# A change to a kernel

A Trainium2 kernel in raw Bass. Each change is traced through the code before it is run; then its result is given, and at the end why.

## The inputs

From the reference program:

~~~python
kernel_name = 'mk_flamingo_gated_d2_seqx_r8_b98d10'
~~~

The reference program's inputs, by name, type and shape:

~~~text
x: float32 [32, 128, 128]
ctx_1024: float32 [32, 128, 128]
g_xattn: float32 [2]
g_ffn: float32 [2]
L0_xattn_Wq: float32 [128, 128]
L0_xattn_bq: float32 [128]
L0_xattn_Wk: float32 [128, 128]
L0_xattn_bk: float32 [128]
L0_xattn_Wv: float32 [128, 128]
L0_xattn_bv: float32 [128]
L0_xattn_Wo: float32 [128, 128]
L0_xattn_bo: float32 [128]
L0_ffn_ln_scale: float32 [128]
L0_ffn_ln_bias: float32 [128]
L0_ffn_attn_w: float32 [128, 128]
L0_ffn_attn_b: float32 [128]
L0_ffn_gate_w: float32 [8, 128]
L0_ffn_w1: float32 [8, 128, 512]
L0_ffn_b1: float32 [8, 512]
L0_ffn_w2: float32 [8, 512, 128]
L0_ffn_b2: float32 [8, 128]
L0_ffn_next_w: float32 [128, 128]
L0_ffn_next_b: float32 [128]
L1_xattn_Wq: float32 [128, 1024]
L1_xattn_Wk: float32 [128, 1024]
L1_xattn_Wv: float32 [128, 1024]
L1_xattn_Wo: float32 [1024, 128]
L1_xattn_bo: float32 [128]
L1_ffn_router_w: float32 [8, 128]
L1_ffn_gate_w: float32 [8, 352, 128]
L1_ffn_up_w: float32 [8, 352, 128]
L1_ffn_down_w: float32 [8, 128, 352]
~~~

## The kernel

This version passes the check below. Parts that the changes do not touch are left out, as marked.

~~~python
from contextlib import ExitStack
import numpy as np
import concourse.bass as bass
from concourse import mybir
ALU = mybir.AluOpType
ACT = mybir.ActivationFunctionType
F32 = mybir.dt.float32
F16 = mybir.dt.float16
BF16 = mybir.dt.bfloat16
I32 = mybir.dt.int32
AX = mybir.AxisListType
P = 128
B = 32
PAIRS = B // 2
H = 16
D0 = P // H
G = 32
HD1 = 64
E = 8
H0 = 4
I1 = 352
CHUNKS = ((0, 128), (128, 128), (256, 96))
EPS = 1e-5
TILES = B + E - 1
AHEAD = 8
TILES_STEP = 3
LISTED = TILES + 2 * TILES_STEP
REGION = B * P + P
# ... lines 29 to 33 left out
ROW = P + 4
def both_products(nc, out, pairs, start=True, stop=True):
    last = None
    for n, (lhsT, rhs) in enumerate(pairs):
        last = nc.tensor.matmul(out, lhsT, rhs, start=start and n == 0, stop=stop and n == len(pairs) - 1,
                                skip_group_check=True)
    return last
class Setup:
    pass
def prepare(nc, ctx, normed, raw, A, k):
    def sb(name, shape, dt=F32):
        return ctx.enter_context(nc.sbuf_tensor(name, shape, dt))
    k.x_sb = sb("x_sb", [P, B + AHEAD, ROW])
# ... lines 47 to 49 left out
    k.ident = sb("ident", [P, P])
    k.gates = sb("gates", [P, 4])
    k.tg = sb("tg", [P, 4])
# ... lines 53 to 69 left out
    k.w_hi = sb("w_hi", [P, SPLIT], F16)
    k.w_lo = sb("w_lo", [P, SPLIT], F16)
    gate, up, wqk = slice(0, E * I1), slice(E * I1, 2 * E * I1), slice(2 * E * I1, SPLIT)
    k.gate_hi, k.gate_lo = (t[:, gate].rearrange("p (e i) -> p e i", e=E) for t in (k.w_hi, k.w_lo))
    k.up_hi, k.up_lo = (t[:, up].rearrange("p (e i) -> p e i", e=E) for t in (k.w_hi, k.w_lo))
    k.wqk_hi, k.wqk_lo = (t[:, wqk].rearrange("p (w t n) -> p w t n", w=2, n=P) for t in (k.w_hi, k.w_lo))
    k.downT = sb("downT", [P, 3, E, P])
    k.routerT = sb("routerT", [P, E])
    k.tile_expert = sb("tile_expert", [1, TILES // TILES_STEP], I32)
    k.tile_row = sb("tile_row", [1, LISTED], I32)
    k.empty_row = sb("empty_row", [P, ROW])
    k.expert_rows = nc.dram_tensor("expert_rows", (E * REGION + (LISTED - B) * P, ROW), F32, kind="Internal").ap()
    k.rows_cleared = ctx.enter_context(nc.semaphore("rows_cleared"))
    k.x_landed = ctx.enter_context(nc.semaphore("x_landed"))
    k.ffn0_landed = ctx.enter_context(nc.semaphore("ffn0_landed"))
    k.norms = Norms(nc, normed, k)
    k.pick_strip = k.norms.xn[:, 1, 1].rearrange("p u n -> p (u n)").bitcast(BF16).rearrange("p (j n) -> p j n", j=4)
    k.w_raw = raw.enter_context(nc.sbuf_tensor("w_raw", [P, SPLIT], F32))
    k.wvT = raw.enter_context(nc.sbuf_tensor("wvT", [P, H // 2, P], F32))
# ... lines 89 to 94 stand in the diff
            return tmp.enter_context(nc.sbuf_tensor(name, shape, dt))
        def sem(name):
            return tmp.enter_context(nc.semaphore(name))
        small = tb("small", [P, 6, P])
        numbers = tb("numbers", [P, B], I32)
        router = tb("router", [E, P])
        router_c = tb("router_c", [E, P])
        router_bn = tb("router_bn", [E, 8])
        banks = [tmp.enter_context(nc.psum_tensor(f"setup_bank{n}", [P, 512], F32)) for n in range(7)]
        names = "small_landed g_landed tg_ready zeroed const_ready moved_ready split_hi numbered centred".split()
        small_landed, g_landed, tg_ready, zeroed, const_ready, moved_ready, split_hi, numbered, centred = map(sem, names)
        with nc.Block() as block:
            @block.sync
            def _(sp):
                for g, name in enumerate(("g_xattn", "g_ffn")):
                    sp.dma_start(k.gates[:, 2 * g:2 * g + 2], on_all(A[name])).then_inc(g_landed, 16)
                for n, name in enumerate(("L0_xattn_Wq", "L0_xattn_Wk", "L0_xattn_Wv", "L0_xattn_Wo",
                                          "L0_ffn_attn_w", "L0_ffn_next_w")):
                    sp.dma_start(small[:, n, :], A[name]).then_inc(small_landed, 16)
                sp.dma_start(router[:, :], A["L1_ffn_router_w"]).then_inc(small_landed, 16)
                load_tokens(sp, A, k, 0, k.x_landed)
                for n, name in enumerate(("L0_xattn_bq", "L0_xattn_bk")):
                    sp.dma_start(k.bias0[:, n:n + 1], column(A[name])).then_inc(k.x_landed, 16)
                sp.dma_start(k.bv0[:, :], on_all(A["L0_xattn_bv"])).then_inc(k.x_landed, 16)
                for n, name in enumerate(("L0_xattn_bo", "L1_xattn_bo")):
                    sp.dma_start(k.bo[:, n, :], on_all(A[name])).then_inc(k.x_landed, 16)
                sp.wait_ge(zeroed, 8)
                sp.dma_start(k.expert_rows[E * REGION:, :].rearrange("(j p) w -> p j w", p=P),
                             k.empty_row[:, :].rearrange("p (a w) -> p a w", a=1).broadcast_to([P, LISTED - B, ROW])).then_inc(k.rows_cleared, 16)
            @block.gpsimd
            def _(pool):
                nc.gpsimd.memset(k.ident[:, :], 0.0).then_inc(const_ready, 1)
                nc.gpsimd.iota(numbers[:, :], pattern=[[P, B]], base=0, channel_multiplier=1).then_inc(numbered, 1)
# ... lines 128 to 130 left out
                pool.wait_ge(zeroed, 2)
# ... lines 132 to 148 left out
            def _(act):
                act.wait_ge(g_landed, 32)
                nc.scalar.activation(k.tg[:, :], k.gates[:, :], ACT.Tanh).then_inc(tg_ready, 1)
            @block.tensor
            def _(pe):
                pe.wait_ge(const_ready, 2)
                pe.wait_ge(small_landed, 16 * 7)
                for n in range(6):
                    nc.tensor.transpose(banks[n][:, 0:P], small[:, n, :], k.ident[:, :]).then_inc(moved_ready, 1)
                pe.wait_ge(centred, 3)
                nc.tensor.transpose(banks[6][:, 0:E], router_c[:, :], k.ident[0:E, 0:E]).then_inc(moved_ready, 1)
            @block.vector
            def _(dve):
# ... lines 162 to 181 left out
                for n in range(3):
                    dve.wait_ge(split_hi, n + 1)
                    nc.vector.tensor_tensor(k.w0T_lo[:, n, :], banks[n][:, 0:P], k.w0T_hi[:, n, :], ALU.subtract).then_inc(split_hi, 1)
                dve.wait_ge(moved_ready, 7)
                dve.wait_ge(tg_ready, 1)
                nc.vector.tensor_scalar(k.wo0[:, :], banks[3][:, 0:P], k.tg[:, 0:1], None, ALU.mult).then_inc(split_hi, 1)
# ... lines 188 to 191 left out
                dve.wait_ge(zeroed, 9)
def keep_awake(nc, k, bank, count):
    for n in range(count):
        nc.tensor.matmul(bank[:, :], k.pick_half[:, 0, :], k.pick_half[:, 0:4, :].rearrange("p h n -> p (h n)"), start=True, stop=True)
# ... lines 196 to 202 left out
def load_tokens(sp, A, k, n, landed):
    some = slice(n * (B // LOADS), (n + 1) * (B // LOADS))
    sp.dma_start(k.x_sb[:, some, 0:P], A["x"][some].rearrange("b t d -> t b d")).then_inc(landed, 16)
    sp.dma_start(k.ctx_sb[:, some, :], A["ctx_1024"][:, some]).then_inc(landed, 16)
def load_weights(nc, sp, A, k):
    ffn0 = 0
    at = 0
    for name, width in (("L1_ffn_gate_w", E * I1), ("L1_ffn_up_w", E * I1), ("L1_xattn_Wq", H * HD1), ("L1_xattn_Wk", H * HD1)):
        sp.dma_start(k.w_raw[:, at:at + width], A[name]).then_inc(k.split_landed, 16)
        at += width
    for t, name in ((k.wvT, "L1_xattn_Wv"), (k.wo1, "L1_xattn_Wo")):
        sp.dma_start(t[:, :, :], A[name].rearrange("(j p) n -> p j n", p=P)).then_inc(k.late_landed, 16)
    for n, name in enumerate(("L0_ffn_ln_scale", "L0_ffn_ln_bias", "L0_ffn_attn_b", "L0_ffn_next_b")):
        sp.dma_start(k.ffn_cols[:, n:n + 1], column(A[name])).then_inc(k.ffn0_landed, 16)
        ffn0 += 16
    sp.dma_start(k.w1[:, :, :], A["L0_ffn_w1"].rearrange("e d h -> d e h")).then_inc(k.ffn0_landed, 16)
    sp.dma_start(k.w2[:, :, :, :].rearrange("p e c n -> p (e c) n"),
                 A["L0_ffn_w2"].rearrange("e (c p) n -> p (e c) n", p=P)).then_inc(k.ffn0_landed, 16)
    with nc.allow_non_contiguous_dma(reason="small bias columns"):
        sp.dma_start(k.b1[:, :, :].rearrange("p e c -> p (e c)"),
# ... lines 223 to 228 stand in the diff
class Norms:
    def __init__(self, nc, ctx, k):
        def sb(name, shape):
            return ctx.enter_context(nc.sbuf_tensor("n_" + name, shape, F32))
        def sem(name):
            return ctx.enter_context(nc.semaphore("n_" + name))
        self.nc, self.k = nc, k
        self.carrier = sb("carrier", [P, 3])
        self.half = sb("half", [P, 2])
        self.bn = sb("bn", [P, 2, 2, 6])
        self.stats = sb("stats", [P, 2, 2, 2])
        self.var = sb("var", [P, 2, 2])
        self.rstd = sb("rstd", [P, 2, 2])
        self.xn = sb("xn", [P, 2, 2, 2, P])
        self.primed, self.bn_done, self.stats_ready, self.var_ready, self.rstd_ready, self.once_ready, self.twice_ready = map(
            sem, "primed bn_done stats_ready var_ready rstd_ready once_ready twice_ready".split())
    def x(self, n):
        return self.k.x_sb[:, bass.ds(n, 1), 0:P].rearrange("p a n -> p (a n)")
    def prime(self, dve):
        nc = self.nc
        nc.vector.memset(self.half[:, :], -0.5).then_inc(self.primed, 1)
        nc.vector.memset(self.carrier[:, 0:2], 0.0).then_inc(self.primed, 1)
        dve.wait_ge(self.primed, 2)
    def statistics(self, dve, g, w, s):
# ... lines 253 to 255 left out
        for u in range(2):
            nc.vector.bn_stats(self.bn[:, s, u, :], self.xn[:, w, 0, u, :] if s else self.x(2 * g + u)).then_inc(self.bn_done, 1)
        alone(nc, dve, self.carrier, self.bn_done, 4 * g + 2 * s + 2)
        for u in range(2):
            nc.vector.bn_aggr(self.stats[:, s, u, :], self.bn[:, s, u, :]).then_inc(self.stats_ready, 1)
        dve.wait_ge(self.stats_ready, 4 * g + 2 * s + 2)
        nc.vector.tensor_scalar(self.var[:, s, :], self.stats[:, s, :, 1], EPS, None, ALU.add).then_inc(self.var_ready, 1)
    def deviations(self, pool, g, s):
        pool.wait_ge(self.var_ready, 2 * g + s + 1)
        self.nc.gpsimd.tensor_tensor(self.rstd[:, s, :], self.var[:, s, :], self.half[:, :], ALU.pow).then_inc(self.rstd_ready, 1)
    def normalised(self, dve, g, w, s):
        dve.wait_ge(self.rstd_ready, 2 * g + s + 1)
        for u in range(2):
            self.nc.vector.tensor_scalar(self.xn[:, w, s, u, :], self.xn[:, w, 0, u, :] if s else self.x(2 * g + u),
                                         self.stats[:, s, u, 0:1], self.rstd[:, s, u:u + 1], ALU.subtract, ALU.mult)\
                .then_inc(self.twice_ready if s else self.once_ready, 1)
def prepare_second_layer(nc, k, norms):
    with ExitStack() as ctx:
        def sem(name):
            return ctx.enter_context(nc.semaphore("w_" + name))
# ... lines 276 to 281 left out
        with nc.Block() as block:
            @block.gpsimd
            def _(pool):
                pool.wait_ge(norms.primed, 2)
                for m in range(4):
                    norms.deviations(pool, m // 2, m % 2)
            @block.tensor
            def _(pe):
                pe.wait_ge(k.late_landed, 16 * 2)
                for u in range(2):
                    for t in range(4):
                        for half in range(2):
                            some = slice(HD1 * half, HD1 * half + HD1)
                            last = nc.tensor.matmul(banks[2 * u + half][:, t * P:t * P + P], k.wvT[some, 4 * u + t, :], k.wo1[some, 4 * u + t, :],
                                                    start=True, stop=True, tile_position=(HD1 * half, 0))
                    last.then_inc(folded, 1)
            @block.scalar
            def _(act):
                for n in range(4):
                    act.wait_ge(folded, n // 2 + 1)
                    nc.scalar.activation(k.M_hi[:, there(n), :], source(n), ACT.Identity, scale=k.tg[:, 1:2]).then_inc(M_hi_ready, 1)
            @block.vector
            def _(dve):
# ... lines 305 to 328 left out
def first_attention(nc, A, k):
# ... lines 330 to 332 left out
    LOOP = (1, 7)
    with ExitStack() as ctx:
        def sb(name, shape, dt=F32):
            return ctx.enter_context(nc.sbuf_tensor("l0_" + name, shape, dt))
        def sem(name):
            return ctx.enter_context(nc.semaphore("l0_" + name))
        carrier = sb("carrier", [P, 3])
        taker = sb("taker", [P, 2])
        bn = sb("bn", [P, 2, 6])
        stats = sb("stats", [P, 2, 2])
# ... lines 343 to 345 left out
        T_hi = sb("T_hi", [P, P], F16)
        T_lo = sb("T_lo", [P, P], F16)
# ... lines 348 to 358 left out
        a_bank, b_bank = ([ctx.enter_context(nc.psum_tensor(f"l0_{name}{n}", [P, 512], F32)) for n in range(2)] for name in ("a", "b"))
        front_bank, stack_bank, misc_bank, sum_bank = (
            ctx.enter_context(nc.psum_tensor(f"l0_{name}", [P, 512], F32)) for name in ("front", "stack_bank", "misc", "sum_bank"))
# ... lines 362 to 367 left out
        def row(t, n):
            return t[:, bass.ds(n, 1), 0:P].rearrange("p a n -> p (a n)")
        def every_step(engine, step):
            for n in range(FIRST, DEEP * LOOP[0]):
                step(n, n, lambda ahead, n=n: 0 <= n + ahead < B)
            with engine.Fori(*LOOP) as i:
                for s in range(DEEP):
                    step(DEEP * i + s, DEEP * LOOP[0] + s, lambda ahead: True)
            for n in range(DEEP * LOOP[1], LAST):
                step(n, n, lambda ahead, n=n: 0 <= n + ahead < B)
        with nc.Block() as block:
            @block.sync
            def _(sp):
                for n in range(1, LOADS):
                    load_tokens(sp, A, k, n, tokens_landed)
                k.ffn0_total = load_weights(nc, sp, A, k)
                for e in range(E):
                    sp.dma_start(k.expert_rows[e * REGION:(e + 1) * REGION, :].rearrange("(j p) w -> p j w", p=P),
                                 k.empty_row[:, :].rearrange("p (a w) -> p a w", a=1).broadcast_to([P, REGION // P, ROW])).then_inc(k.rows_cleared, 16)
            @block.vector
            def _(dve):
# ... lines 389 to 397 left out
                def statistics(n, s):
                    if s == B // LOADS:
                        dve.wait_ge(tokens_landed, TOKEN_LOADS)
                    if s >= 2:
                        dve.wait_ge(xn_ready, n - 1)
                    nc.vector.bn_stats(bn[:, s % 2, :], row(k.x_sb, n)).then_inc(bn_done, 1)
                    alone(nc, dve, carrier, bn_done, n + 1)
                    nc.vector.bn_aggr(stats[:, s % 2, :], bn[:, s % 2, :]).then_inc(stats_ready, 1)
                def transposed_lo(n):
                    dve.wait_ge(T_hi_ready, n + 1)
                    nc.vector.tensor_tensor(T_lo[:, :], front_bank[:, 0:P], T_hi[:, :], ALU.subtract).then_inc(T_lo_ready, 1)
# ... lines 409 to 442 left out
                def step(n, s, live):
# ... lines 444 to 469 left out
            def _(pool):
                pool.wait_ge(primed, 7)
                def step(n, s, live):
# ... lines 473 to 485 left out
                def split(c):
                    some = bass.ds(c * SPLIT_STEP, SPLIT_STEP)
                    nc.gpsimd.tensor_copy(k.w_hi[:, some], k.w_raw[:, some]).then_inc(w_hi_ready, 1)
                    pool.wait_ge(w_hi_ready, c + 1)
                    nc.gpsimd.tensor_tensor(k.w_lo[:, some], k.w_raw[:, some], k.w_hi[:, some], ALU.subtract)
# ... lines 491 to 502 left out
                def transposed_hi(n):
                    act.wait_ge(T_moved, n + 1)
                    nc.scalar.activation(T_hi[:, :], front_bank[:, 0:P], ACT.Copy).then_inc(T_hi_ready, 1)
# ... lines 506 to 538 left out
            def _(pe):
                def transpose(n, s):
                    pe.wait_ge(xn_ready, n + 1)
                    if s >= 1:
                        pe.wait_ge(qk_lo_ready, 2 * n)
                    if s >= 4:
                        pe.wait_ge(V_ready, n - 3)
                    nc.tensor.transpose(front_bank[:, 0:P], xn[:, s % 2, 0, :], k.ident[:, :]).then_inc(T_moved, 1)
# ... lines 547 to 589 left out
                def score_by_key(n, s, unit):
# ... lines 591 to 593 left out
                    for j in range(4):
                        for r in (2 * unit, 2 * unit + 1):
                            rows = slice(G * r, G * r + G)
                            nc.tensor.matmul(b_bank[r % 2][:, j * P:j * P + P], k.pick_strip[rows, j, :], neg_maxT[rows, :],
                                             start=j == 0, stop=False, tile_position=(G * r, 0), skip_group_check=True)
                    for j in range(4):
                        for r in (2 * unit, 2 * unit + 1):
                            rows = slice(G * r, G * r + G)
# ... lines 602 to 626 left out
                def step(n, s, live):
# ... lines 628 to 659 left out
def first_ffn(nc, A, k, norms):
    with ExitStack() as ctx:
        def sb(name, shape, dt=F32):
            return ctx.enter_context(nc.sbuf_tensor("f0_" + name, shape, dt))
        def sem(name):
            return ctx.enter_context(nc.semaphore("f0_" + name))
# ... lines 666 to 668 left out
        hid = sb("hid", [P, H0, 2 * P])
        eoT = sb("eoT", [P, 2 * P])
        outT = sb("outT", [P, 2 * P])
        t_bank, attn_bank, *hid_bank, eo_bank, next_bank = (
            ctx.enter_context(nc.psum_tensor(f"f0_bank{n}", [P, 512], F32)) for n in range(8))
# ... lines 674 to 677 left out
        with nc.Block() as block:
            @block.sync
            def _(sp):
                for c, (c0, rows) in enumerate(CHUNKS):
                    sp.dma_start(k.downT[0:rows, c, :, :].rearrange("p e n -> p (e n)"), A["L1_ffn_down_w"][c0:c0 + rows, :]).then_inc(k.down_landed, 16)
            @block.vector
            def _(dve):
# ... lines 685 to 721 left out
            def _(pool):
# ... lines 723 to 731 left out
            def _(act):
# ... lines 733 to 735 left out
                def hidden(g, e):
                    for c in range(H0):
                        act.wait_ge(hid_done, H0 * g + c + 1)
                        nc.scalar.activation(hid[:, c, :], hid_bank[c][:, 0:2 * P], ACT.Gelu, bias=k.b1[:, e, c:c + 1])\
                            .then_inc(hid_ready, 1)
# ... lines 741 to 750 left out
            def _(pe):
                pe.wait_ge(k.ffn0_landed, k.ffn0_total)
                def transpose(g, w):
                    pe.wait_ge(norms.twice_ready, 2 * g + 2)
                    for s in range(2):
                        for u in range(2):
                            last = nc.tensor.transpose(t_bank[:, (2 * s + u) * P:(2 * s + u + 1) * P], norms.xn[:, w, s, u, :], k.ident[:, :])
                    last.then_inc(T_moved, 1)
# ... lines 759 to 763 left out
                def first_product(g, e):
                    pe.wait_ge(xa_ready, g + 1)
                    for c in range(H0):
                        nc.tensor.matmul(hid_bank[c][:, 0:2 * P], k.w1[:, e, c * P:c * P + P], xaT[:, :],
                                         start=True, stop=True).then_inc(hid_done, 1)
# ... lines 769 to 788 left out
def second_attention(nc, k):
    Q = 4
    with ExitStack() as ctx:
        def sb(name, shape, dt=F32):
            return ctx.enter_context(nc.sbuf_tensor("l1_" + name, shape, dt))
        def sem(name):
            return ctx.enter_context(nc.semaphore("l1_" + name))
        carrier = sb("carrier", [P, 3])
        taker = sb("taker", [P, 8])
        bn = sb("bn", [P, 2, 6])
        stats = sb("stats", [P, 2, 2])
# ... lines 800 to 802 left out
        T_hi = sb("T_hi", [P, P], F16)
        T_lo = sb("T_lo", [P, P], F16)
# ... lines 805 to 813 left out
        rows = sb("rows", [P, 2, ROW])
# ... lines 815 to 819 left out
        first = sb("first", [P, 2])
        onehot = sb("onehot", [P, 2, E], BF16)
        before = sb("before", [P, P], BF16)
# ... lines 823 to 840 left out
        digits = sb("digits", [1, LISTED // TILES_STEP, TILES_STEP])
        code = sb("code", [1, LISTED // TILES_STEP])
        tz_bank, qk_bank = (ctx.enter_context(nc.psum_tensor(f"l1_{name}", [P, 512], F32)) for name in ("tz", "qk_bank"))
        a_bank, b_bank, pv_bank = (
            [ctx.enter_context(nc.psum_tensor(f"l1_{name}{n}", [P, 512], F32)) for n in range(2)]
            for name in ("a", "b", "pv"))
        names = ("primed bn_done stats_ready norm_step xn_ready bias_added T_moved T_hi_ready T_lo_ready qk_done qk_ready qk_hi_ready qk_lo_ready "
                 "z_done Z_ready scored max_ready maxT_moved maxT_ready shifted exp_done pv_done inv_ready "
                 "summed x_done consts ones_ready rowsT_moved rowsT_ready routed chosen chose ranked placing slots_ready scattered "
                 "tiling ends_ready").split()
        (primed, bn_done, stats_ready, norm_step, xn_ready, bias_added, T_moved, T_hi_ready, T_lo_ready, qk_done, qk_ready, qk_hi_ready, qk_lo_ready,
         z_done, Z_ready, scored, max_ready, maxT_moved, maxT_ready, shifted, exp_done, pv_done, inv_ready,
         summed, x_done, consts, ones_ready, rowsT_moved, rowsT_ready, routed, chosen, chose, ranked, placing, slots_ready, scattered,
         tiling, ends_ready) = map(sem, names)
        SIDE = 2 * (P + 1)
        HALVES = tuple(slice(HD1 * n, HD1 * n + HD1) for n in range(2))
# ... lines 857 to 862 stand in the diff
                    nc.vector.bn_stats(bn[:, w, :], row(k.x_sb, n)).then_inc(bn_done, 1)
                    alone(nc, dve, carrier, bn_done, n + 1)
                    nc.vector.bn_aggr(stats[:, w, :], bn[:, w, :]).then_inc(stats_ready, 1)
                nc.vector.memset(carrier[:, 0:2], 0.0).then_inc(primed, 1)
                nc.vector.memset(work[:, :, 2:3], -0.5).then_inc(primed, 1)
                nc.vector.memset(work[:, :, 3:4], EPS).then_inc(primed, 1)
                dve.wait_ge(primed, 3)
                statistics(0, 0)
                statistics(1, 1)
                nc.vector.memset(neg_max[:, :], 0.0).then_inc(primed, 1)
                nc.vector.memset(Z[:, :, :, P:P + 1], 1.0).then_inc(primed, 1)
                nc.vector.tensor_scalar(bias_row[:, :], k.bo[:, 1, :], k.tg[:, 1:2], None, ALU.mult).then_inc(primed, 1)
                nc.vector.memset(taker[:, :], 0.0).then_inc(summed, 4)
# ... lines 876 to 878 left out
                def transposed_lo(n):
                    dve.wait_ge(T_hi_ready, n + 1)
                    nc.vector.tensor_tensor(T_lo[:, :], tz_bank[:, 0:P], T_hi[:, :], ALU.subtract).then_inc(T_lo_ready, 1)
# ... lines 882 to 890 left out
                def sums(n, w, m):
# ... lines 892 to 897 left out
                    for h, total in enumerate((row(k.x_sb, n), acc[:, w, 0:P])):
                        j = 2 * m + h
                        if m == 0 and h == 1:
                            dve.wait_ge(x_done, n + 1)
                            nc.vector.tensor_scalar(total, O[:, h, 0:P], inv[:, j:j + 1], None, ALU.mult).then_inc(summed, 1)
# ... lines 903 to 967 left out
                def step(n, u, route=None, first=False):
# ... lines 969 to 1033 left out
                done = [0]
# ... lines 1035 to 1066 left out
            def _(pool):
# ... lines 1068 to 1074 left out
                def bias(n, column):
                    take(column, xn_ready, n + 1)
                    nc.gpsimd.tensor_tensor(row(k.x_sb, n), row(k.x_sb, n), bias_row[:, :], ALU.add).then_inc(bias_added, 1)
                def scatter(j):
                    take(1, slots_ready, j + 1)
                    for v in range(2):
                        nc.gpsimd.indirect_dma_start(k.expert_rows[:, :], bass.IndirectOffsetOnAxis(slot_i[:, v:v + 1], 0),
                                                     rows[:, v, :], None).then_inc(scattered, 16)
# ... lines 1083 to 1124 left out
            def _(act):
                act.wait_ge(primed, 6)
                nc.scalar.activation(carrier[:, 2:3], carrier[:, 0:1], ACT.Exp).then_inc(exp_done, 4)
                def transposed_hi(n):
                    act.wait_ge(T_moved, n + 1)
                    nc.scalar.activation(T_hi[:, :], tz_bank[:, 0:P], ACT.Copy).then_inc(T_hi_ready, 1)
# ... lines 1131 to 1138 left out
                def exponentials(n, u, half):
                    act.wait_ge(shifted, 2 * n + u + 1)
                    at = 2 * Q * u + Q * half
                    nc.scalar.activation(probs[:, at:at + Q, :].rearrange("p h n -> p (h n)"), b_bank[half][:, :], ACT.Exp,
                                         scale=float(HD1) ** -0.5).then_inc(exp_done, 1)
# ... lines 1144 to 1177 left out
            def _(pe):
                pe.wait_ge(primed, 6)
                def transpose(n, w, wait=True):
                    pe.wait_ge(xn_ready, n + 1)
                    if wait:
                        pe.wait_ge(Z_ready, Q * n - Q + 2)
                    nc.tensor.transpose(tz_bank[:, 0:P], xn[:, w, :], k.ident[:, :]).then_inc(T_moved, 1)
                def project(n, m, u, wait=True):
# ... lines 1186 to 1189 left out
                    hi, lo = ((row(k.cT_hi, n), row(k.cT_lo, n)) if m else (T_hi[:, :], T_lo[:, :]))
                    for t in range(Q):
                        w_hi, w_lo = (v[:, m, Q * u + t, :] for v in (k.wqk_hi, k.wqk_lo))
# ... lines 1193 to 1275 left out
                transpose(1, 1, wait=False)
                project(1, 0, 0)
                def step(n, u, route=None, first=False):
# ... lines 1279 to 1303 left out
                step(0, 0, first=True)
                step(1, 1)
                pe.wait_ge(consts, CONSTS)
                pe.wait_ge(ones_ready, 2)
                with pe.Fori(1, PAIRS) as i:
                    for u in range(2):
                        step(2 * i + u, u, i - 1)
                for m in range(6, 8):
                    weigh(B - 1, 1, m)
                pe.wait_ge(exp_done, 4 * B + 4)
                keep_awake(nc, k, b_bank[0], 10)
                pe.wait_ge(x_done, B + 2)
                for v in range(2):
                    route_transpose(PAIRS - 1, v)
                keep_awake(nc, k, b_bank[0], 2)
# ... lines 1319 to 1511 stand in the diff
        with ExitStack() as normed:
            with ExitStack() as raw:
                prepare(nc, ctx, normed, raw, A, k)
                first_attention(nc, A, k)
                prepare_second_layer(nc, k, k.norms)
            first_ffn(nc, A, k, k.norms)
        second_attention(nc, k)
        second_ffn(nc, k, out.rearrange("b t d -> (b t) d"))
_NAMES = ['x', 'ctx_1024', 'g_xattn', 'g_ffn', 'L0_xattn_Wq', 'L0_xattn_bq', 'L0_xattn_Wk', 'L0_xattn_bk', 'L0_xattn_Wv',
          'L0_xattn_bv', 'L0_xattn_Wo', 'L0_xattn_bo', 'L0_ffn_ln_scale', 'L0_ffn_ln_bias', 'L0_ffn_attn_w', 'L0_ffn_attn_b',
          'L0_ffn_w1', 'L0_ffn_b1', 'L0_ffn_w2', 'L0_ffn_b2', 'L0_ffn_next_w', 'L0_ffn_next_b', 'L1_xattn_Wq', 'L1_xattn_Wk',
# ... lines 1523 to 1542 left out
~~~

## The check

Each version is built for the chip and then run in the instruction-level simulator with its race detector on. The run must end, and the outputs must be finite and agree with the reference within bounds. A version can fail by a data race, a semaphore race, a deadlock, NaN or inf, wrong values, a read of memory that it has not written, or a refusal by the build. The simulator fills memory that was never written with NaN and refuses most reads of bytes that still belong to an earlier tile. The race detector takes semaphore waits and drains, with what follows from them, as order. Queue order serves between TensorE's matmuls and transposes, except in the row-tile case below; on another engine it does not order a compute instruction's write after an earlier compute instruction's read, whatever the distance. It also counts as data races, when nothing orders them, two engines on one PSUM bank and 32-partition quadrant, reads included; two matmuls from different row tiles of one tiling mode into one bank and quadrant; and two Pool instructions in which different Q7 cores both read or both write the same 16 partitions, the cores being counted from each operand's start partition. A wait on an engine's compute instruction covers its earlier compute instructions. Most reads of SBUF or PSUM bytes last written under another tensor's name are refused, padding included.

## Change 1, to the kernel above

~~~diff
--- before.py
+++ after.py
@@ -89,6 +89,7 @@
     k.wo1 = raw.enter_context(nc.sbuf_tensor("wo1", [P, H // 2, P], F32))
     k.late_landed = ctx.enter_context(nc.semaphore("late_landed"))
     k.split_landed = ctx.enter_context(nc.semaphore("split_landed"))
+    k.rows_landed = [ctx.enter_context(nc.semaphore("rows_landed_" + name)) for name in ("even", "odd")]
     k.down_landed = ctx.enter_context(nc.semaphore("down_landed"))
     with ExitStack() as tmp:
         def tb(name, shape, dt=F32):
@@ -223,6 +224,14 @@
                      A["L0_ffn_b1"].rearrange("e (c p) -> p (e c)", p=P)).then_inc(k.ffn0_landed, 16)
         sp.dma_start(k.b2[:, :], A["L0_ffn_b2"].rearrange("e p -> p e")).then_inc(k.ffn0_landed, 16)
     return ffn0 + 64
+def load_rows(nc, sp, k, i, p, half_i, wait=True):
+    _, starts = nc.values_load_multi_w_load_instructions(k.tile_row[0:1, bass.ds(TILES_STEP * i, TILES_STEP)], [mybir.EngineType.SP], min_val=0,
+                                                         max_val=E * REGION + (LISTED - B - 1) * P)
+    if wait:
+        sp.wait_ge(k.rows_landed[p], 16 * TILES_STEP * half_i)
+    for v in range(TILES_STEP):
+        sp.dma_start(k.x_sb[:, bass.ds(TILES_STEP * i + v, 1), :].rearrange("p a w -> p (a w)"),
+                     k.expert_rows[bass.ds(starts[v], P), :]).then_inc(k.rows_landed[p], 16)
 def alone(nc, dve, carrier, semaphore, value):
     dve.wait_ge(semaphore, value)
     nc.vector.tensor_copy(carrier[:, 1:2], carrier[:, 0:1])
@@ -857,6 +866,12 @@
         def row(t, n):
             return t[:, bass.ds(n, 1), 0:P].rearrange("p a n -> p (a n)")
         with nc.Block() as block:
+            @block.sync
+            def _(sp):
+                sp.wait_ge(ends_ready, 5)
+                sp.wait_ge(scattered, 16 * B)
+                for i in range(2):
+                    load_rows(nc, sp, k, i, i, 0, wait=False)
             @block.vector
             def _(dve):
                 def statistics(n, w):
@@ -1319,193 +1334,223 @@
                 route_logits(PAIRS - 1)
                 keep_awake(nc, k, b_bank[0], 5)
                 route_ranks(PAIRS - 1)
-                keep_awake(nc, k, b_bank[0], 40)
+                keep_awake(nc, k, b_bank[0], 4)
+                pe.wait_ge(slots_ready, PAIRS)
+                keep_awake(nc, k, b_bank[0], 15)
+                pe.wait_ge(ends_ready, 5)
+                pe.wait_ge(scattered, 16 * B)
+                keep_awake(nc, k, b_bank[0], 12)
 def second_ffn(nc, k, out):
     U = TILES_STEP
     STEPS = TILES // U
+    LOOP = 4
+    rows = k.x_sb
     with ExitStack() as ctx:
         def sb(name, shape, dt=F32):
             return ctx.enter_context(nc.sbuf_tensor("f1_" + name, shape, dt))
         def sem(name):
             return ctx.enter_context(nc.semaphore("f1_" + name))
-        rows = sb("rows", [P, TILES + 2 * U, ROW])
+        WIDE = len(CHUNKS) * P
         carrier = sb("carrier", [P, 3])
         bn = sb("bn", [P, U, 6])
         stats = sb("stats", [P, U, 2])
-        var = sb("var", [P, U])
+        var = sb("var", [P, 2, U])
+        neg_mean = sb("neg_mean", [P, 2, U])
         half = sb("half", [P, U])
-        rstd = sb("rstd", [P, U])
+        rstd = sb("rstd", [P, 2, U])
+        shift = sb("shift", [P, 2, U])
         hn = sb("hn", [P, U, P])
-        T_hi = sb("T_hi", [P, U * P], F16)
-        T_lo = sb("T_lo", [P, U * P], F16)
-        silu = sb("silu", [P, U, I1])
-        hid = sb("hid", [P, U, I1])
-        hidT = sb("hidT", [P, U, len(CHUNKS), P])
-        result = sb("result", [P, U, P])
-        taker = sb("taker", [P, 2 + U])
-        token = sb("token", [P, U], mybir.dt.uint32)
-        t_bank, *bank = [ctx.enter_context(nc.psum_tensor(f"f1_bank{n}", [P, 512], F32)) for n in range(1 + 2 * U)]
+        T_hi = sb("T_hi", [P, 2, U * P], F16)
+        T_lo = sb("T_lo", [P, 2, U * P], F16)
+        silu = sb("silu", [P, U, WIDE])
+        hidT = sb("hidT", [P, 2, U, WIDE])
+        result = sb("result", [P, 2, U, P])
+        taker = sb("taker", [P, 2])
+        token = sb("token", [P, 2, U], mybir.dt.uint32)
+        t_bank, out_bank, *bank = [ctx.enter_context(nc.psum_tensor(f"f1_bank{n}", [P, 512], F32)) for n in range(2 + 2 * U)]
         gate_bank, up_bank = bank[:U], bank[U:]
-        names = ("primed landed bn_done stats_ready var_ready rstd_ready hn_ready T_moved T_hi_ready T_lo_ready gate_done up_done "
-                 "silu_ready hid_ready hidT_moved hidT_ready down_done token_ready result_ready result_free stored").split()
-        (primed, landed, bn_done, stats_ready, var_ready, rstd_ready, hn_ready, T_moved, T_hi_ready, T_lo_ready, gate_done, up_done,
-         silu_ready, hid_ready, hidT_moved, hidT_ready, down_done, token_ready, result_ready, result_free, stored) = map(sem, names)
-        PIECES = ((P, slice(0, 2)), (CHUNKS[2][1], slice(2, 3)))
+        names = ("primed zeroed taker_ready bn_done stats_ready var_ready rstd_done rstd_ready hn_ready T_moved T_hi_ready T_lo_ready gate_done up_done "
+                 "silu_ready hid_ready down_done token_ready result_ready stored_even stored_odd").split()
+        (primed, zeroed, taker_ready, bn_done, stats_ready, var_ready, rstd_done, rstd_ready, hn_ready, T_moved, T_hi_ready, T_lo_ready, gate_done, up_done,
+         silu_ready, hid_ready, down_done, token_ready, result_ready, stored_even, stored_odd) = map(sem, names)
+        stored = (stored_even, stored_odd)
         def row(n):
             return rows[:, bass.ds(n, 1), 0:P].rearrange("p a n -> p (a n)")
+        def every_step(engine, step):
+            step(0, 0, 0)
+            with engine.Fori(0, LOOP) as m:
+                for s in (1, 2):
+                    step(2 * m + s, 1 + m if s == 2 else m, s % 2)
+            for i in range(2 * LOOP + 1, STEPS + 1):
+                step(i, i // 2, i % 2, last=i)
         with nc.Block() as block:
             @block.sync
             def _(sp):
-                with sp.Fori(0, STEPS + 2) as i:
-                    _, starts = nc.values_load_multi_w_load_instructions(k.tile_row[0:1, bass.ts(i, U)], [mybir.EngineType.SP], min_val=0,
-                                                                         max_val=E * REGION + (LISTED - B - 1) * P)
-                    sp.wait_ge(landed, 16 * U * (i + 1))
-                    for v in range(U):
-                        sp.dma_start(rows[:, bass.ds(U * i + v, 1), :].rearrange("p a w -> p (a w)"),
-                                     k.expert_rows[bass.ds(starts[v], P), :]).then_inc(landed, 16)
+                with sp.Fori(1, STEPS // 2) as m:
+                    for s in range(2):
+                        load_rows(nc, sp, k, 2 * m + s, s, m)
+                load_rows(nc, sp, k, STEPS - 1, 0, STEPS // 2)
             @block.vector
             def _(dve):
                 nc.vector.memset(carrier[:, 0:2], 0.0).then_inc(primed, 1)
-                nc.vector.memset(var[:, :], 1.0).then_inc(landed, 16 * U)
-                nc.vector.memset(half[:, :], -0.5).then_inc(result_ready, U)
-                dve.wait_ge(primed, 1)
-                dve.wait_ge(landed, 16 * U)
-                def statistics(i):
-                    dve.wait_ge(landed, 16 * U * (i + 2))
+                nc.vector.memset(half[:, :], -0.5).then_inc(primed, 1)
+                for t in bank:
+                    nc.vector.memset(t[CHUNKS[2][1]:P, 2 * P:3 * P], 0.0).then_inc(zeroed, 1)
+                dve.wait_ge(primed, 2)
+                def statistics(i, half_i, p, wait=True):
+                    dve.wait_ge(k.rows_landed[p], 16 * U * (half_i + 1))
                     for v in range(U):
                         nc.vector.bn_stats(bn[:, v, :], row(U * i + v)).then_inc(bn_done, 1)
                     alone(nc, dve, carrier, bn_done, U * i + U)
                     for v in range(U):
                         nc.vector.bn_aggr(stats[:, v, :], bn[:, v, :]).then_inc(stats_ready, 1)
                     dve.wait_ge(stats_ready, U * i + U)
-                    nc.vector.tensor_scalar(var[:, :], stats[:, :, 1], EPS, None, ALU.add).then_inc(var_ready, 1)
-                def normalised(i):
-                    dve.wait_ge(rstd_ready, i + 1)
-                    for v in range(U):
-                        nc.vector.tensor_scalar(hn[:, v, :], row(U * i + v), stats[:, v, 0:1], rstd[:, v:v + 1],
-                                                ALU.subtract, ALU.mult).then_inc(hn_ready, 1)
-                def transposed_lo(i):
+                    if wait:
+                        dve.wait_ge(rstd_ready, i - 1)
+                    nc.vector.tensor_scalar(var[:, p, :], stats[:, :, 1], EPS, None, ALU.add).then_inc(var_ready, 1)
+                    nc.vector.tensor_scalar(neg_mean[:, p, :], stats[:, :, 0], -1.0, None, ALU.mult).then_inc(var_ready, 1)
+                def transposed_lo(i, p):
                     dve.wait_ge(T_hi_ready, i + 1)
-                    nc.vector.tensor_tensor(T_lo[:, :], t_bank[:, 0:U * P], T_hi[:, :], ALU.subtract).then_inc(T_lo_ready, 1)
-                def hidden(i, v):
+                    nc.vector.tensor_tensor(T_lo[:, p, :], t_bank[:, 0:U * P], T_hi[:, p, :], ALU.subtract).then_inc(T_lo_ready, 1)
+                def hidden(i, v, p):
                     dve.wait_ge(up_done, U * i + v + 1)
                     dve.wait_ge(silu_ready, U * i + v + 1)
-                    nc.vector.tensor_tensor(hid[:, v, :], up_bank[v][:, 0:I1], silu[:, v, :], ALU.mult).then_inc(hid_ready, 1)
-                statistics(0)
-                normalised(0)
-                statistics(1)
-                transposed_lo(0)
-                normalised(1)
-                for v in range(U):
-                    hidden(0, v)
-                with dve.Fori(0, STEPS) as i:
-                    statistics(i + 2)
-                    transposed_lo(i + 1)
-                    dve.wait_ge(result_free, i + 1)
-                    nc.vector.tensor_copy(token[:, :], rows[:, bass.ts(i, U), P]).then_inc(token_ready, 1)
+                    nc.vector.tensor_tensor(hidT[:, p, v, :], up_bank[v][:, 0:WIDE], silu[:, v, :], ALU.mult).then_inc(hid_ready, 1)
+                def results(i, v, half_i, p):
+                    if v == 0:
+                        dve.wait_ge(stored[p], 16 * U * half_i)
+                        nc.vector.tensor_copy(token[:, p, :], rows[:, bass.ds(U * i, U), P]).then_inc(token_ready, 1)
+                    dve.wait_ge(down_done, U * i + v + 1)
+                    nc.vector.scalar_tensor_tensor(out=result[:, p, v, :], in0=out_bank[:, 0:P], scalar=k.tg[:, 3:4],
+                                                   in1=row(U * i + v), op0=ALU.mult, op1=ALU.add).then_inc(result_ready, 1)
+                def step(i, half_i, p, last=None):
+                    if last is None or last + 1 < STEPS:
+                        transposed_lo(i + 1, 1 - p)
                     for v in range(U):
-                        dve.wait_ge(down_done, U * i + v + 1)
-                        nc.vector.scalar_tensor_tensor(out=result[:, v, :], in0=up_bank[v][:, 0:P], scalar=k.tg[:, 3:4],
-                                                       in1=row(U * i + v), op0=ALU.mult, op1=ALU.add).then_inc(result_ready, 1)
-                    normalised(i + 2)
-                    for v in range(U):
-                        hidden(i + 1, v)
+                        if last is None and not isinstance(i, int) or last is not None:
+                            results(i - 1, v, half_i - 1 + p, 1 - p)
+                        if last is None or last < STEPS:
+                            hidden(i, v, p)
+                        if v == 1 and (last is None or last + 3 < STEPS):
+                            statistics(i + 3, half_i + 1 + p, 1 - p)
+                statistics(0, 0, 0, wait=False)
+                statistics(1, 0, 1, wait=False)
+                transposed_lo(0, 0)
+                statistics(2, 1, 0)
+                every_step(dve, step)
             @block.gpsimd
             def _(pool):
-                pool.wait_ge(primed, 1)
-                nc.gpsimd.memset(taker[:, :], 0.0).then_inc(result_free, 1)
+                pool.wait_ge(primed, 2)
+                nc.gpsimd.memset(taker[:, :], 0.0).then_inc(taker_ready, 1)
                 last_row = pool.to_reg(B * P - 1)
-                pool.wait_ge(result_free, 1)
-                def deviation(i):
-                    pool.wait_ge(var_ready, i + 1)
-                    nc.gpsimd.tensor_tensor(rstd[:, :], var[:, :], half[:, :], ALU.pow).then_inc(rstd_ready, 1)
-                pool.wait_ge(result_ready, U)
-                for i in range(2):
-                    deviation(i)
-                with pool.Fori(0, STEPS) as i:
-                    deviation(i + 2)
+                def deviation(i, p, wait=True):
+                    pool.wait_ge(var_ready, 2 * i + 2)
+                    if wait:
+                        pool.wait_ge(hn_ready, U * (i - 1))
+                    nc.gpsimd.tensor_tensor(rstd[:, p, :], var[:, p, :], half[:, :], ALU.pow).then_inc(rstd_done, 1)
+                    pool.wait_ge(rstd_done, i + 1)
+                    nc.gpsimd.tensor_tensor(shift[:, p, :], neg_mean[:, p, :], rstd[:, p, :], ALU.mult).then_inc(rstd_ready, 1)
+                def scatter(i, p):
                     pool.wait_ge(token_ready, i + 1)
+                    pool.wait_ge(result_ready, U * i + U)
+                    pool.wait_ge(taker_ready, i + 1)
+                    nc.gpsimd.tensor_tensor(taker[:, 1:2], taker[:, 0:1], taker[:, 0:1], ALU.add).then_inc(taker_ready, 1)
                     for v in range(U):
-                        pool.wait_ge(result_ready, U * (i + 1) + v + 1)
-                        nc.gpsimd.tensor_tensor(taker[:, 1 + v:2 + v], taker[:, 0:1], taker[:, 0:1], ALU.add)
-                        nc.gpsimd.indirect_dma_start(out, bass.IndirectOffsetOnAxis(token[:, v:v + 1], 0), result[:, v, :], None,
-                                                     bounds_check=last_row, oob_is_err=False).then_inc(stored, 16)
-                    pool.wait_ge(stored, 16 * U * (i + 1))
-                    nc.gpsimd.tensor_tensor(taker[:, 1 + U:2 + U], taker[:, 0:1], taker[:, 0:1], ALU.add).then_inc(result_free, 1)
-                pool.wait_ge(stored, 16 * TILES)
+                        nc.gpsimd.indirect_dma_start(out, bass.IndirectOffsetOnAxis(token[:, p, v:v + 1], 0), result[:, p, v, :], None,
+                                                     bounds_check=last_row, oob_is_err=False).then_inc(stored[p], 16)
+                def step(i, half_i, p, last=None):
+                    if last is None or last + 3 < STEPS:
+                        deviation(i + 3, 1 - p)
+                    if last is not None or not isinstance(i, int):
+                        scatter(i - 1, 1 - p)
+                deviation(0, 0, wait=False)
+                deviation(1, 1, wait=False)
+                deviation(2, 0)
+                every_step(pool, step)
+                for p in range(2):
+                    pool.wait_ge(stored[p], 16 * U * ((STEPS + 1 - p) // 2))
             @block.scalar
             def _(act):
-                act.wait_ge(primed, 1)
+                act.wait_ge(primed, 2)
                 nc.scalar.activation(carrier[:, 2:3], carrier[:, 0:1], ACT.Silu)
-                def transposed_hi(i):
+                def normalised(i, p, wait=True):
+                    act.wait_ge(rstd_ready, i + 1)
+                    if wait:
+                        act.wait_ge(T_moved, i)
+                    for v in range(U):
+                        nc.scalar.activation(hn[:, v, :], row(U * i + v), ACT.Identity, bias=shift[:, p, v:v + 1],
+                                             scale=rstd[:, p, v:v + 1]).then_inc(hn_ready, 1)
+                def transposed_hi(i, p):
                     act.wait_ge(T_moved, i + 1)
-                    nc.scalar.activation(T_hi[:, :], t_bank[:, 0:U * P], ACT.Copy).then_inc(T_hi_ready, 1)
+                    nc.scalar.activation(T_hi[:, p, :], t_bank[:, 0:U * P], ACT.Copy).then_inc(T_hi_ready, 1)
                 def gated(i, v):
                     act.wait_ge(gate_done, U * i + v + 1)
-                    nc.scalar.activation(silu[:, v, :], gate_bank[v][:, 0:I1], ACT.Silu).then_inc(silu_ready, 1)
-                def hidden_transposed(i, v):
-                    act.wait_ge(hidT_moved, U * i + v + 1)
-                    for height, c in PIECES:
-                        nc.scalar.activation(hidT[0:height, v, c, :], gate_bank[v][0:height, 0:len(CHUNKS) * P].rearrange("p (c n) -> p c n", n=P)[:, c, :],
-                                             ACT.Copy).then_inc(hidT_ready, 1)
-                transposed_hi(0)
-                for v in range(U):
-                    gated(0, v)
-                with act.Fori(0, STEPS) as i:
-                    for v in range(U):
-                        hidden_transposed(i, v)
-                    transposed_hi(i + 1)
-                    for v in range(U):
-                        gated(i + 1, v)
+                    nc.scalar.activation(silu[:, v, :], gate_bank[v][:, 0:WIDE], ACT.Silu).then_inc(silu_ready, 1)
+                def step(i, half_i, p, last=None):
+                    if last is None or last + 1 < STEPS:
+                        transposed_hi(i + 1, 1 - p)
+                    if last is None or last < STEPS:
+                        for v in range(U):
+                            if v == 2 and (last is None or last + 2 < STEPS):
+                                normalised(i + 2, p)
+                            gated(i, v)
+                normalised(0, 0, wait=False)
+                transposed_hi(0, 0)
+                normalised(1, 1)
+                every_step(act, step)
             @block.tensor
             def _(pe):
                 def experts(i):
                     packed = pe.value_load(k.tile_expert[0:1, bass.ds(i, 1)], min_val=0, max_val=E ** (2 * U) - 1)
                     values = [pe.snap((packed >> (3 * n)) & (E - 1)) for n in range(2 * U)]
                     return values[:U], values[U:]
-                def transpose(i):
+                def transpose(i, wait=True):
                     pe.wait_ge(hn_ready, U * i + U)
+                    if wait:
+                        pe.wait_ge(T_lo_ready, i)
                     for v in range(U):
                         last = nc.tensor.transpose(t_bank[:, v * P:v * P + P], hn[:, v, :], k.ident[:, :])
                     last.then_inc(T_moved, 1)
-                def first_product(i, v, e, hi, lo, bank, done):
-                    T = [t[:, v * P:v * P + P] for t in (T_hi, T_lo)]
-                    weights = [w[:, bass.ds(e, 1), :].rearrange("p a n -> p (a n)") for w in (hi, lo)]
-                    both_products(nc, bank[v][:, 0:I1], [(T[0], weights[0]), (T[0], weights[1]), (T[1], weights[0])]).then_inc(done, 1)
-                def first_products(i, experts):
-                    pe.wait_ge(T_lo_ready, i + 1)
-                    for v in range(U):
-                        if v == 0:
-                            first_product(i, v, experts[v], k.gate_hi, k.gate_lo, gate_bank, gate_done)
-                        pe.wait_ge(result_ready, U * i + v + 1)
-                        first_product(i, v, experts[v], k.up_hi, k.up_lo, up_bank, up_done)
-                    for v in range(1, U):
-                        first_product(i, v, experts[v], k.gate_hi, k.gate_lo, gate_bank, gate_done)
-                def transpose_hidden(i, v):
-                    pe.wait_ge(hid_ready, U * i + v + 1)
-                    for c, (c0, height) in enumerate(CHUNKS):
-                        last = nc.tensor.transpose(gate_bank[v][0:height, c * P:c * P + P], hid[:, v, c0:c0 + height], k.ident[:, :])
-                    last.then_inc(hidT_moved, 1)
-                def second_product(i, v, e):
-                    pe.wait_ge(hidT_ready, 2 * (U * i + v) + 2)
+                def first_products(i, v, p, e, free=True):
+                    if v == 0:
+                        pe.wait_ge(T_lo_ready, i + 1)
+                    if free:
+                        pe.wait_ge(hid_ready, U * (i - 1) + v + 1)
+                    T = [t[:, p, v * P:v * P + P] for t in (T_hi, T_lo)]
+                    for hi, lo, bank, done in ((k.gate_hi, k.gate_lo, gate_bank, gate_done), (k.up_hi, k.up_lo, up_bank, up_done)):
+                        for c, (c0, height) in enumerate(CHUNKS):
+                            w_hi, w_lo = (w[:, bass.ds(e, 1), c0:c0 + height].rearrange("p a n -> p (a n)") for w in (hi, lo))
+                            last = both_products(nc, bank[v][0:height, c * P:c * P + P], [(w_hi, T[0]), (w_hi, T[1]), (w_lo, T[0])])
+                        last.then_inc(done, 1)
+                def second_product(i, v, p, e, beside=True):
+                    if not beside:
+                        pe.wait_ge(hid_ready, U * i + v + 1)
+                    pe.wait_ge(result_ready, U * i + v)
                     for c, (_, height) in enumerate(CHUNKS):
-                        last = nc.tensor.matmul(up_bank[v][:, 0:P], hidT[0:height, v, c, :],
+                        last = nc.tensor.matmul(out_bank[:, 0:P], hidT[0:height, p, v, c * P:c * P + P],
                                                 k.downT[0:height, c, bass.ds(e, 1), :].rearrange("p a n -> p (a n)"),
                                                 start=c == 0, stop=c == len(CHUNKS) - 1)
                     last.then_inc(down_done, 1)
+                def step(i, half_i, p, last=None):
+                    first = last is None and isinstance(i, int)
+                    was, now = experts(0 if first else i - 1)
+                    if last is None or last + 1 < STEPS:
+                        transpose(i + 1)
+                    for v in range(U):
+                        if last is None or last < STEPS:
+                            first_products(i, v, p, was[v] if first else now[v], free=not first)
+                        if not first:
+                            second_product(i - 1, v, 1 - p, was[v], beside=last is None or last < STEPS)
                 pe.wait_ge(k.down_landed, 16 * len(CHUNKS))
-                keep_awake(nc, k, gate_bank[0], 30)
-                now, _ = experts(0)
-                transpose(0)
-                first_products(0, now)
-                with pe.Fori(0, STEPS) as i:
-                    now, coming = experts(i)
-                    for v in range(U):
-                        transpose_hidden(i, v)
-                    transpose(i + 1)
-                    for v in range(U):
-                        second_product(i, v, now[v])
-                    first_products(i + 1, coming)
+                keep_awake(nc, k, out_bank, 6)
+                pe.wait_ge(k.rows_landed[0], 16 * U)
+                keep_awake(nc, k, out_bank, 5)
+                pe.wait_ge(var_ready, 2)
+                keep_awake(nc, k, out_bank, 5)
+                pe.wait_ge(zeroed, 2 * U)
+                transpose(0, wait=False)
+                keep_awake(nc, k, out_bank, 5)
+                every_step(pe, step)
 def build(nc, A, out):
     with ExitStack() as ctx:
         k = Setup()
~~~

### Trace

1. Inventory of the diff.
- `prepare`: two persistent semaphores, `k.rows_landed[0/1]`.
- `load_rows`: loads three entries of `tile_row` and issues three DMAs from `expert_rows` into `k.x_sb` rows 3i to 3i+2.
- `second_attention`: a new sync body waits `ends_ready` 5 and `scattered` 512, then loads steps 0 and 1. The PE tail is cut into keep-awake groups with waits.
- `second_ffn`: `rows` becomes `k.x_sb`; var, neg_mean, rstd, shift, T_hi, T_lo, hidT, result and token get two slots; `hid` goes; `out_bank` is added; the first product comes out transposed; normalisation moves to ACT; stores use two semaphores; `every_step` drives DVE, Pool, ACT and PE.

2. Trip counts. TILES = 39, U = 3, STEPS = 13, LOOP = 4. `every_step` gives step 0; m = 0..3 gives (1,0,1),(2,1,0)…(7,3,1),(8,4,0); then 9..13 give (9,4,1),(10,5,0),(11,5,1),(12,6,0),(13,6,1). Rows reach 38 of 40, so `x_sb` holds them. `experts(i - 1)` at i = 13 reads entry 12 of 13.

3. Loads. Steps 0 and 1 are issued unwaited. m = 1..5 waits `rows_landed[s]` at 48m, then issues 2m+s; step 12 waits 288 = 48·6, after six even loads. DVE waits 48·(half_i+1): step 0 asks for 3 with half 1 (odd, 96), step 1 asks for 4 with half 2 (even, 144), step 9 asks for 12 with half 6 (even, 336 = 48·7). A batch is issued only once its predecessor's full count stands, so partial completions of two batches cannot mix.

4. Could the early loads overwrite `x_sb` rows 0..5 while attention still uses them? `scattered` 16·32 is two DMAs for each of 16 pairs. The scatter takes `slots_ready` j+1 from later DVE work, and a wait on an engine's compute instruction covers its earlier compute instructions. The fill of `tile_row`, the meaning of `ends_ready` 5 and the wait on `rows_cleared` are in left-out lines, so this cannot be fully settled. Later rows are loaded after the attention block ends.

5. PSUM space: 2 + 6 = 8 banks, exactly 16 KiB per partition. In SBUF, the 23,760-byte `rows` and `hid` leave; hidT grows by 4,608 bytes and the doubled tiles add a few KiB. The footprint shrinks.

6. Unwritten PSUM? ACT reads `gate_bank[v][:, 0:WIDE]`, but chunk 2 writes only partitions 0..95. The memset of `t[CHUNKS[2][1]:P, 2 * P:3 * P]` fills 96..127, columns 256..383, in six banks; PE waits `zeroed` 6, and gate_done/up_done carry that order on. Height 96 ends on a quadrant edge. The Trainium skill's PSUM page says `first_mm` clears bits over the bank and the written quadrants, not data. Each chunk's group finishes before the next starts, so earlier sums stay.

7. Operand meaning. lhsT = w [128, height] and rhs = T [d, token] give hidden by token, which is hidT directly. The three hi/lo products are kept. The second product uses hidT [height, token] against downT [height, d]. Multiplying up PSUM by silu SBUF has a single PSUM input. ACT computes rstd·x + shift with shift = −mean·rstd, the same normalisation.

8. Statistics. `bn_aggr` of step 1 rewrites `stats`, which the two tensor_scalars of step 0 read. `alone(... bn_done, U * i + U)` waits on bn_stats issued after them, covering both. `bn` reuse is closed by the stats_ready wait. var[p] and neg_mean[p] at step i wait `rstd_ready` i−1, which is the shift of step i−2.

9. Pool. deviation(2) waits var_ready 6 (two per step) and hn_ready 3, so ACT has finished with slot 0 of rstd and shift. Its own earlier shift read is also behind that, since ACT waited rstd_ready. pow to shift is a Pool read-after-write, closed by `pool.wait_ge(rstd_done, i + 1)`.

10. t_bank and hn. ACT writes hn for step i after T_moved ≥ i. PE transpose(i) waits T_lo_ready ≥ i, and T_lo follows T_hi, so both readers are done and never overlap. T_hi[p] at step i follows T_moved i+1; the PE issued first_products(i−2) before that transpose, so it is covered.

11. Gate and up banks. first_products(i, v) waits hid_ready 3(i−1)+v+1: that DVE read followed silu_ready, so both banks and silu[v] are free. The same wait makes hidT ready for second_product(i−1, v). At i = 13 `beside` is false and the explicit wait is used. hidT[p] is rewritten after up_done of step i, behind second_product(i−2). `out_bank` needs result_ready 3j+v, all earlier results, before it is rewritten.

12. Stores. results(0) waits stored[0] ≥ 0, results(1) waits stored[1] ≥ 0, results(2) has half 1−1+1 = 1 and waits 48; in the loop's second half, half is (1+m)−1 = m. scatter(2) needs results(2), so no later increment mixes in. The finals are 48·7 and 48·6. Taker writes are chained through taker_ready. Two steps' scatters may be in flight together, but tokens are distinct by design, and three unordered scatters already flew within one step.

13. Deadlock? Start: statistics 0 and 1, deviations 0 and 1, normalised(0), transpose(0), T_hi, T_lo, statistics(2) with rstd_ready 1, deviation(2) with hn_ready 3. PE step 0: transpose(1) needs hn 6 and T_lo 1. ACT step 0 puts normalised(2) before gated(0,2), needing rstd_ready 3 and T_moved 2, both upstream. A middle step 5: DVE does T_lo(6), results(4,0), hidden(5,0), results(4,1), hidden(5,1), statistics(8), and so on. PE sp(4,1) needs result 13, just produced. ACT normalised(7) needs deviation(7), from Pool step 4, fed by DVE step 4. DVE's stored wait in step 5 needs scatter(2), in Pool step 3. No cycle. At the end, statistics stop at 12 (step 9), normalised at 12 (step 10), transposes at 12 (step 11).

14. PE tail in attention: slots_ready 16, ends_ready 5 and scattered 512 come after PE's last route_ranks, so PE owes nothing further. The added keep-awakes use b_bank[0], as did the 40 before.

15. Build risk. Unrolling calls `experts` eight times (1 + 2 + 5), about 56 registers if none is recycled, and the stationary operand now has a register offset. The Trainium skill does not say how either is bounded, and no printed line shows a refusal.

16. Weighing. No printed line leads to a fault. The riskiest access is the early write of `x_sb` and read of `expert_rows`, held by `sp.wait_ge(scattered, 16 * B)` with `ends_ready` 5. Next comes the unwritten strip, closed by the six memsets and `pe.wait_ge(zeroed, 2 * U)`. The forecast is a pass, with the remaining doubt on unseen semaphore counts and registers.

Verdict before the run: it passes the check (chance of passing: 76 in 100).

### Result

The version passed the check.

## Why change 1 passed

A near version failed with a semaphore race:

~~~text
SemaphoreRace: DVE (I-6910) waits for semaphore $215 f1_primed >= 8, which can be met by DVE (I-6901) (incremented it to 1), DVE (I-6902) (incremented it to 2), DVE (I-6903) (incremented it to 3), DVE (I-6904) (incremented it to 4), Pool (I-7284) (incremented it to 5), DVE (I-6905) (incremented it to 6), DVE (I-6906) (incremented it to 7), DVE (I-6907) (incremented it to 8) and also by DVE (I-6901) (incremented it to 1), DVE (I-6902) (incremented it to 2), DVE (I-6903) (incremented it to 3), DVE (I-6904) (incremented it to 4), DVE (I-6905) (incremented it to 6), DVE (I-6906) (incremented it to 7), DVE (I-6907) (incremented it to 8), DVE (I-6908) (incremented it to 9): on hardware the wait ma [cut]
~~~

From that version to this one (the hunks that bear on the fault; one other is left out):

~~~diff
--- before.py
+++ after.py
@@ -1370,7 +1370,7 @@
         t_bank, out_bank, *bank = [ctx.enter_context(nc.psum_tensor(f"f1_bank{n}", [P, 512], F32)) for n in range(2 + 2 * U)]
         gate_bank, up_bank = bank[:U], bank[U:]
-        names = ("primed bn_done stats_ready var_ready rstd_done rstd_ready hn_ready T_moved T_hi_ready T_lo_ready gate_done up_done "
+        names = ("primed zeroed taker_ready bn_done stats_ready var_ready rstd_done rstd_ready hn_ready T_moved T_hi_ready T_lo_ready gate_done up_done "
                  "silu_ready hid_ready down_done token_ready result_ready stored_even stored_odd").split()
-        (primed, bn_done, stats_ready, var_ready, rstd_done, rstd_ready, hn_ready, T_moved, T_hi_ready, T_lo_ready, gate_done, up_done,
+        (primed, zeroed, taker_ready, bn_done, stats_ready, var_ready, rstd_done, rstd_ready, hn_ready, T_moved, T_hi_ready, T_lo_ready, gate_done, up_done,
          silu_ready, hid_ready, down_done, token_ready, result_ready, stored_even, stored_odd) = map(sem, names)
         stored = (stored_even, stored_odd)
@@ -1396,6 +1396,6 @@
                 nc.vector.memset(half[:, :], -0.5).then_inc(primed, 1)
                 for t in bank:
-                    nc.vector.memset(t[CHUNKS[2][1]:P, 2 * P:3 * P], 0.0).then_inc(primed, 1)
-                dve.wait_ge(primed, 2 + 2 * U)
+                    nc.vector.memset(t[CHUNKS[2][1]:P, 2 * P:3 * P], 0.0).then_inc(zeroed, 1)
+                dve.wait_ge(primed, 2)
                 def statistics(i, half_i, p, wait=True):
                     dve.wait_ge(k.rows_landed[p], 16 * U * (half_i + 1))
@@ -1442,7 +1442,6 @@
             def _(pool):
                 pool.wait_ge(primed, 2)
-                nc.gpsimd.memset(taker[:, :], 0.0).then_inc(primed, 1)
+                nc.gpsimd.memset(taker[:, :], 0.0).then_inc(taker_ready, 1)
                 last_row = pool.to_reg(B * P - 1)
-                pool.wait_ge(primed, 3 + 2 * U)
                 def deviation(i, p, wait=True):
                     pool.wait_ge(var_ready, 2 * i + 2)
@@ -1455,5 +1454,6 @@
                     pool.wait_ge(token_ready, i + 1)
                     pool.wait_ge(result_ready, U * i + U)
-                    nc.gpsimd.tensor_tensor(taker[:, 1:2], taker[:, 0:1], taker[:, 0:1], ALU.add)
+                    pool.wait_ge(taker_ready, i + 1)
+                    nc.gpsimd.tensor_tensor(taker[:, 1:2], taker[:, 0:1], taker[:, 0:1], ALU.add).then_inc(taker_ready, 1)
                     for v in range(U):
                         nc.gpsimd.indirect_dma_start(out, bass.IndirectOffsetOnAxis(token[:, p, v:v + 1], 0), result[:, p, v, :], None,
@@ -1548,5 +1548,5 @@
                 pe.wait_ge(var_ready, 2)
                 keep_awake(nc, k, out_bank, 5)
-                pe.wait_ge(primed, 2 + 2 * U)
+                pe.wait_ge(zeroed, 2 * U)
                 transpose(0, wait=False)
                 keep_awake(nc, k, out_bank, 5)
~~~

The easiest place to break is the start of `second_ffn`, where the memsets that fill `t[CHUNKS[2][1]:P, 2 * P:3 * P]` are counted. In the near version the DVE gave `primed` eight increments (carrier, half, six banks), and the Pool memset of `taker` gave a ninth once `primed` reached 2.

The wait `dve.wait_ge(primed, 2 + 2 * U)` is for 8. The message lists two ways to reach it: DVE I-6901 to I-6907 plus Pool I-7284, or DVE increments with I-6908 included. In the first way I-6908, by its place in the order the last bank memset, need not have finished. The PE waited on the same count of 8; the message names only the DVE wait.

This version gives each count one source. `primed` gets two DVE increments and every waiter asks for 2. `zeroed` gets six from the DVE, and `pe.wait_ge(zeroed, 2 * U)` asks for all six. `taker_ready` is raised and awaited by Pool alone.

The deciding rule is the one behind the message: an increment that a wait below the final total does not count, and that could meet it in place of one that it counts, must be ordered after the wait or after the increments that the wait counted. The pass shows nothing about the chip, and a chip run of the near version is not run.

The trace in hindsight. The forecast was right. Step 6, with step 16, came nearest to the deciding line: it counted six memsets against `zeroed` 6. It did not ask whether another engine also raises that semaphore, nor count the increments of `primed`; that was the near version's fault. Recounted, steps 3, 9, 11, 12 and 13 agree with the code.



Step 4 rested on left-out lines about `ends_ready` and `tile_row`, and "tokens are distinct by design" in step 12 on an unprinted fact. The pass settles for the check the doubts about early `x_sb` loads, and the register and operand doubts of step 15 for the build.

To carry over. When a change adds increments to a start-up semaphore, list every engine that raises it and the final total; a wait below that total needs each increment that it does not count, and that could meet it in place of one that it counts, to be ordered after the wait or after the increments that it counts, as separate `zeroed` and `taker_ready` give here.
